# A change to a kernel

A Trainium2 kernel in raw Bass. Each change is traced through the code before it is run; then its result is given, and at the end why.

## The inputs

From the reference program:

~~~python
kernel_name = 'mk_seq_postln_d2_jaxref_r4_7ae0bc'
~~~

The reference program's inputs, by name, type and shape:

~~~text
L0_attn_x: float32 [2, 1024, 512]
L0_attn_cos: float32 [1024, 32]
L0_attn_sin: float32 [1024, 32]
L0_attn_Wq: float32 [512, 512]
L0_attn_Wk: float32 [512, 512]
L0_attn_Wv: float32 [512, 512]
L0_attn_Wo: float32 [512, 512]
L0_ffn_gate_up_packed: int32 [2816, 64]
L0_ffn_gate_up_scales: float16 [4, 2816]
L0_ffn_down_packed: int32 [512, 176]
L0_ffn_down_scales: float16 [11, 512]
L1_attn_Wq: float32 [32, 512]
L1_attn_Wk: float32 [32, 512]
L1_attn_Wog: float32 [512, 512]
L1_attn_Wig: float32 [512, 512]
L1_attn_Wo: float32 [512, 512]
L1_attn_g_norm_w: float32 [512]
L1_ffn_router_weight: float32 [512]
L1_ffn_router_bias: float32 [1]
L1_ffn_w1: float32 [512, 2048]
L1_ffn_b1: float32 [2048]
L1_ffn_w2: float32 [2048, 512]
L1_ffn_b2: float32 [512]
~~~

## The kernel

This version passes the check below. Parts that the changes do not touch are left out, as marked.

~~~python
from contextlib import ExitStack
import concourse.bass as bass
from concourse import mybir
F32 = mybir.dt.float32
F32R = mybir.dt.float32r
F16 = mybir.dt.float16
I32 = mybir.dt.int32
U16 = mybir.dt.uint16
ALU = mybir.AluOpType
ACT = mybir.ActivationFunctionType
AX = mybir.AxisListType
ds = bass.ds
P = 128
NB = 2
T = 1024
C = 512
KC = C // P
BLK = 512
TB = BLK // P
NBLK = NB * T // BLK
# ... lines 21 to 53 left out
class Constants:
    def __init__(self, nc, ctx):
        def sb(name, shape, dt=F32):
            return ctx.enter_context(nc.sbuf_tensor(name, shape, dt))
        self.ident = sb("ident", [P, P])
        self.ones = sb("ones", [P, P])
        self.before = sb("before", [P, P])
# ... lines 61 to 95 left out
class Carried:
    def __init__(self, nc, ctx):
# ... lines 98 to 100 left out
        ctx.enter_context(nc.sbuf_tensor("arena", [P, size // 4], F32))
        self.ps = ctx.enter_context(nc.psum_tensor("ps", [P, 8, 512], F32))
        put = self.put
# ... lines 104 to 117 left out
    def put(self, name, shape, at, dt=F32):
        return self.nc.alloc_sbuf_tensor_at(name, shape, dt, offset=self.at + int(at * 1024))
def linear_attention(nc, x_in, xT, wT, gu_packed, gu_scales, dn_packed, dn_scales, dn_parts, carried, const):
    ctx, sems = ExitStack(), []
    ctx.callback(clear_semaphores, nc, sems)
    with ctx:
        def sb(name, shape, dt=F32):
            return ctx.enter_context(nc.sbuf_tensor(name, shape, dt))
# ... lines 126 to 128 left out
        put = carried.put
# ... lines 130 to 170 left out
        ps = carried.ps
        KV, SMALL, PROJ, GROUP, ROWS_T = 0, 1, 4, 4, 0
# ... lines 173 to 433 left out
        def _(dve):
# ... lines 435 to 469 left out
            def kv_blocks(b):
# ... lines 471 to 475 left out
                dve.tensor_tensor(kv[b][:, :, :].rearrange("p g (h e) -> p g h e", e=DH),
                                  sums[:, :, 0:DH].unsqueeze(2).to_broadcast([P, KC, HG, DH]),
                                  mask.unsqueeze(1).to_broadcast([P, KC, HG, DH]), ALU.mult).then_inc(s_kvb, 1)
                dve.tensor_tensor(k_sum[b][:, :, PAD:PAD + SEL], sums[:, :, DH:DH + 1].to_broadcast([P, KC, HG]),
                                  mask[:, :, 0].unsqueeze(1).to_broadcast([P, KC, HG]), ALU.mult).then_inc(s_ks, 1)
# ... lines 481 to 492 left out
            def normalised(b, h, g):
                dve.wait_ge(s_bc, 2 * b + h + 1)
                dve.tensor_tensor(q[b][h][:, g, :], ps[:, GROUP + g, :], q[b][h][:, g, :], ALU.mult).then_inc(s_qs, 1)
# ... lines 496 to 501 left out
            def residual(b, t):
# ... lines 503 to 507 left out
                dve.tensor_tensor(r, ps[:, Y_BANK[b][t], :], r, ALU.add).then_inc(s_r, 1)
            def statistics(b, t):
# ... lines 510 to 517 left out
                dve.tensor_scalar(var[t % 2][:, :], mv[mv_of(b, t)][:, 1:2], LN_EPS, None, ALU.add).then_inc(s_var, 1)
# ... lines 519 to 526 left out
            dve.tensor_scalar(shift[:, :], lane[:, :], -1.0, 28.0, ALU.mult, ALU.add).then_inc(s_shift, 1)
# ... lines 528 to 611 left out
        def _(pool):
# ... lines 613 to 623 left out
            for i in range(NB * NT - 1):
# ... lines 625 to 631 left out
                pool.tensor_tensor(scale[:, :], var[i % 2][:, :], const.minus_half[:, 0:1], ALU.pow).then_inc(s_rstd, 1)
                if i < NB * NT - 2:
                    pool.wait_ge(s_rstd, i + 1)
                    pool.tensor_scalar(off[i % 2][:, :], mv[t % 3][:, 0:1], scale[:, :], -1.0, ALU.mult, ALU.mult).then_inc(s_shf, 1)
        @block.tensor
        def _(pe):
            def warm_up(count):
                pe.wait_ge(const.steps, 1)
                for _ in range(count):
                    pe.matmul(ps[:, 3, 0:P], const.ones[:, :], const.ones[:, :], start=True, stop=True)
            def tile_kv(b, n, weights=(WK, WV)):
                i = NT * b + n
                h, t = n // TB, n % TB
                bank = PROJ + 2 * (n % 2)
# ... lines 646 to 706 left out
            def normalisers(b, h):
# ... lines 708 to 713 left out
                for t in range(TB):
                    for g in range(KC):
                        ins = pe.matmul(ps[g * DH:(g + 1) * DH, SMALL, 0:P], k_sum[b][:, g, PAD - SEL * t:PAD - SEL * t + DH],
                                        q[b][h][:, g, t * P:(t + 1) * P], start=(t == 0), stop=(t == TB - 1), skip_group_check=True)
# ... lines 718 to 753 left out
            def transpose_rows(c):
# ... lines 755 to 757 left out
                for t in range(TB):
                    ins = pe.transpose(ps[:, ROWS_T, t * P:(t + 1) * P], x[0][:, t, c * P:(c + 1) * P], const.ident[:, :])
# ... lines 760 to 799 left out
class FinishRows:
    def __init__(self, nc, x, y, junk, const, sb, sem):
        self.x, self.y, self.junk, self.const = x, y, junk, const
        self.ss = sb("ss", [P, TB])
        self.ms = sb("fms", [P, TB])
# ... lines 805 to 811 left out
        self.s_ss = sem("squares_summed")
        self.s_ms = sem("mean_square_ready")
# ... lines 814 to 820 left out
    def take(self, act, b, t, y, s_dn):
        act.wait_ge(s_dn, IT * (b + 1))
        act.wait_ge(self.s_r, TB * b)
        act.activation(self.y[:, t, :], y, ACT.Copy).then_inc(self.s_ye, 1)
    def squares(self, act, b, tiles):
        act.wait_ge(self.s_ye, TB * (b + 1))
        act.wait_ge(self.s_ms, b)
        for t in tiles:
            act.wait_ge(self.s_ss, TB * b + t)
            act.activation(self.junk[:, :], self.y[:, t, :], ACT.Square, accum_out=self.ss[:, t:t + 1]).then_inc(self.s_ss, 1)
    def mean_square(self, dve, b):
        dve.wait_ge(self.s_ss, TB * b + TB)
        dve.tensor_scalar(self.ms[:, :], self.ss[:, :], 1.0 / C, RMS_EPS, ALU.mult, ALU.add).then_inc(self.s_ms, 1)
    def inverse_rms(self, pool, b):
        pool.wait_ge(self.s_ms, b + 1)
        pool.tensor_tensor(self.rms[:, :], self.ms[:, :], self.const.minus_half[:, :], ALU.pow).then_inc(self.s_rms, 1)
    def residual(self, dve, b, t):
# ... lines 838 to 840 left out
        dve.scalar_tensor_tensor(out=x[:, t, :], in0=self.y[:, t, :], scalar=self.rms[:, t:t + 1], in1=x[:, t, :],
                                 op0=ALU.mult, op1=ALU.add).then_inc(self.s_r, 1)
# ... lines 843 to 848 left out
    def variance(self, dve, b):
# ... lines 850 to 854 left out
        dve.tensor_scalar(self.var[:, :], self.mv[:, :, 1], LN_EPS, None, ALU.add).then_inc(self.s_var, 1)
    def inverse_std(self, pool, b):
        pool.wait_ge(self.s_var, b + 1)
        pool.tensor_tensor(self.rstd[:, :], self.var[:, :], self.const.minus_half[:, :], ALU.pow).then_inc(self.s_rstd, 1)
# ... lines 859 to 865 left out
    def normalise(self, dve, b, t):
# ... lines 867 to 869 left out
        dve.tensor_scalar(x[:, t, :], x[:, t, :], self.mv[:, t, 0:1], self.rstd[:, t:t + 1], ALU.subtract,
                          ALU.mult).then_inc(self.s_out, 1)
HALF = 64
DK = 32
DOWN = 2
GLA_EPS = 1e-5
# ... lines 876 to 879 left out
def feed_forward_to_end(nc, carried, dn_packed, dn_parts, wqkT, wogT, wigT, woT, norm_w, router_w, router_b, x3, score,
                        w1, b1, w2, b2, pairs, out, const):
    ctx, sems = ExitStack(), []
    ctx.callback(nc.clear_and_free_semaphores, sems)
    with ctx:
        def sb(name, shape, dt=F32):
            return ctx.enter_context(nc.sbuf_tensor(name, shape, dt))
# ... lines 887 to 891 left out
        REP = P // DK
        w_cols = [P, C, C, C]
        put = carried.put
# ... lines 895 to 918 left out
        p_lo = put("p_lo", [P, KC, BLK], 176, F32R)
        q_state = put("q_state", [P, TB, REP, DK], 72)
        k_end = put("k_end", [P, TB, DK], 74)
# ... lines 922 to 928 stand in the diff
        soft = put("soft", [P, TB, REP, DK], 194)
        decay = put("decay", [P, 4, TB, DK], 196)
        qx, qs, kx, ks = (put(name, [P, TB, DK], 198 + i / 2) for i, name in enumerate(("qx", "qs", "kx", "ks")))
        k_pair = put("k_pair", [P, TB, 2, DK], 200)
        q_pair = put("q_pair", [P, TB, 2, DK], 201)
# ... lines 934 to 942 left out
        dec = sb("dec", [P, TB])
        ms = sb("ms", [P, TB])
# ... lines 945 to 985 left out
        p_st = put("p_st", [P, 2, 6], 150 + 4 / 8)
        p_mv = [put(f"p_mv{i}", [P, 2, 2], 150 + (5 + i) / 8) for i in range(2)]
        p_var = [put(f"p_var{i}", [P, 2], 150 + (7 + i) / 8) for i in range(2)]
# ... lines 989 to 995 stand in the diff
        LATE_Y = 1
        s_nw = sem("norm_w_loaded")
        s_w = [sem(f"gw_loaded{i}") for i in range(NW)]
# ... lines 999 to 1021 left out
        s_ftt = sem("features_transposed")
        s_pt = sem("pairs_taken")
        s_qt = sem("queries_taken")
        s_a = sem("scores_done")
        s_at = sem("scores_masked")
        s_su = sem("state_update_done")
        s_s = sem("state_ready")
        s_two = sem("two_chunks_done")
        s_pz = sem("pair_rows_zeroed")
        s_o = sem("o_done")
# ... lines 1032 to 1034 left out
        s_ss = sem("o_squares_summed")
# ... lines 1036 to 1039 left out
        s_sg = sem("gsilu_done")
# ... lines 1041 to 1045 left out
        s_ms = sem("gmean_square_ready")
# ... lines 1047 to 1084 left out
        s_sb = sem("scores_taken")
        s_cnt = sem("counted")
# ... lines 1087 to 1120 left out
        rows = FinishRows(nc, x, y_sb, f_junk, const, sb, sem)
        block = ctx.enter_context(nc.Block())
        LAST = NBLK - 1
# ... lines 1124 to 1132 left out
        def qk_bank(n):
            return F if n else FG
        def token_bank(n):
            return TOK if n else FG + 1
        def tokens(n):
            if n == 0:
                return first_tokens[:, :, :]
            return ps[:, token_bank(n), :].rearrange("p (t f) -> p t f", t=TB)[:, :, 0:2 * DK]
        def gate_bank(n, m):
            return (0, 1, 2, AS)[m] if n == 0 else (Y, 0, Y, 1)[m]
        def out_at(n, j):
            return (3 + j % 2, slice((j // 2) * P, (j // 2 + 1) * P)) if n == 0 else (j, slice(0, P))
        def out_chunks(n):
            if n == 0:
                return ps[:, 3:5, 0:2 * P].rearrange("p a (h c) -> p h a c", c=P)
# ... lines 1148 to 1155 stand in the diff
            return FG + c if k <= NBLK + 1 else F
        NPL = NB * NT8 // 2
        NPB = NPL // NB
        PLAIN_0 = 2
# ... lines 1160 to 1171 left out
        def _(sp):
# ... lines 1173 to 1186 left out
            sp.dma_start(w_raw[WQK][:, :, 0:2 * DK], wqkT).then_inc(s_w[WQK], 16)
            sp.dma_start(w_raw[WQK][:, :, 2 * DK:P], wqkT).then_inc(s_w[WQK], 16)
# ... lines 1189 to 1199 left out
            sp.dma_start(rw_sb[:, :], router_w.to_broadcast([P, C])).then_inc(s_rw, 16)
            def chunk(n):
                kind, i = chunks[n]
                if n == 0:
# ... lines 1204 to 1210 stand in the diff
            def store(n):
                for t in range(TB):
                    sp.wait_ge(s_out, TB * n + t + 1)
                    sp.dma_start(x3[TB * n + t, :, :], x[n][:, t, :]).then_inc(s_sto[n], 16)
# ... lines 1215 to 1246 left out
        def _(act):
            def weight_high(i):
                act.wait_ge(s_w[i], 32 if i == WQK else 16)
                act.activation(w_hi[i][:, :, :], w_raw[i][:, :, :], ACT.Copy).then_inc(s_wh, 1)
            def x_high(k, c):
                act.wait_ge(s_tp, KC * (k - 1) + c + 1)
                act.activation(xt_hi[k % 2][:, c, :], ps[:, x_bank(k, c), :], ACT.Copy).then_inc(s_xth, 1)
            def down_values(j):
# ... lines 1255 to 1257 left out
                act.activation(dn_val[:, j - DN_SLOTS, :], nib[j - DN_SLOTS][:, :].bitcast(F16)[:, 1:2 * C:2], ACT.Copy,
                               scale=FP16_UNBIAS).then_inc(s_dv, 1)
            def first_group(b, j, part):
# ... lines 1261 to 1266 left out
                act.activation(acc[part][u // 2 % 2][:, :], ps[:, FG, :], ACT.Copy, scale=gu_scale[:, part * IT + j, 0:1]).then_inc(s_g0, 1)
# ... lines 1268 to 1273 left out
            def f_high(k):
                act.wait_ge(s_h, k + 1)
                act.wait_ge(s_dn, max(0, k - HS + 1))
                act.activation(f_hi[k % HS][:, :], f_sg[k % 2][:, :], ACT.Copy).then_inc(s_hh, 1)
            def take_qk(n):
                act.wait_ge(s_qk, n + 1)
                act.wait_ge(s_sum, n)
                act.activation(qk_f[:, :], ps[:, qk_bank(n), :], ACT.Copy).then_inc(s_qkf, 1)
            def take_first_tokens():
                act.wait_ge(s_tok, 1)
                act.activation(first_tokens[:, :, :], ps[:, token_bank(0), :].rearrange("p (t f) -> p t f", t=TB)[:, :, 0:2 * DK],
                               ACT.Copy).then_inc(s_tkc, 1)
            def exponentials(n):
                act.wait_ge(s_qx, n + 1)
                act.activation(kx[:, :, :], tokens(n)[:, :, DK:2 * DK], ACT.Exp, scale=-1.0).then_inc(s_ke, 1)
                act.activation(qx[:, :, :], qx[:, :, :], ACT.Exp).then_inc(s_qe, 1)
            def softplus(n):
# ... lines 1291 to 1294 left out
                act.activation(soft[:, :, :, :], kx[:, :, :].unsqueeze(2).to_broadcast([P, TB, REP, DK]), ACT.Ln, bias=1.0).then_inc(s_sp, 1)
            def decays(n):
                act.wait_ge(s_sum, n + 1)
                act.wait_ge(s_s, TB * n)
                act.activation(decay[:, :, :, :].rearrange("p a t d -> p (a t d)"), ps[:, qk_bank(n), :], ACT.Exp, scale=-1.0)
                act.activation(grow[:, :, :].rearrange("p t d -> p (t d)"), ps[:, qk_bank(n), 0:P], ACT.Exp)
                act.activation(dec[:, :], ps[:, token_bank(n), D_COL:D_COL + TB], ACT.Exp, scale=-1.0).then_inc(s_dec, 1)
            def take_pairs(n, t):
                i = TB * n + t
                act.wait_ge(s_ftt, i + 1)
                if n:
# ... lines 1306 to 1318 stand in the diff
                act.wait_ge(s_go, KC * n)
                act.wait_ge(s_of, TB * n)
                act.activation(chunks_of_tile(n, o_hi[:, :, t * P:(t + 1) * P]), out_chunks(n), ACT.Copy).then_inc(s_oh, 1)
            def silu(n, m):
# ... lines 1323 to 1326 left out
                elif m >= 2:
                    act.wait_ge(s_ss, TB * n + TB)
                act.activation(sg[m][:, :], ps[:, gate_bank(n, m), :], ACT.Silu).then_inc(s_sg, 1)
            def fold_norm_w(chunks_of_c):
                act.wait_ge(s_nw, 16)
                act.wait_ge(s_w[WO], 16)
                for c in chunks_of_c:
                    act.activation(w_hi[WO][:, c, :], w_raw[WO][:, c, :], ACT.Copy, scale=nw[:, c:c + 1]).then_inc(s_fold, 1)
            def p_high(n, m):
                act.wait_ge(s_p, KC * n + m + 1)
                act.wait_ge(s_y, TB * n)
                act.activation(p_hi[:, m, :], sg[m][:, :], ACT.Copy).then_inc(s_ph, 1)
            def upper_half(n):
# ... lines 1340 to 1353 left out
                act.activation(m_hi[n][:, :, :], raw(n), ACT.Copy).then_inc(m_wh, 1)
# ... lines 1355 to 1358 left out
            def take_scores(b, bank):
                act.wait_ge(s_bc, b + 1)
                act.activation(scores[b][:, :].rearrange("p (a n) -> p a n", a=2), ps[:, bank:bank + 2, :], ACT.Copy).then_inc(s_sb, 1)
            def selected_high(b):
                for c in range(KC):
                    act.wait_ge(m_tp, KC * b + c + 1)
                    act.activation(mxt_hi[:, c, :], ps[:, H + c, :], ACT.Copy).then_inc(m_xth, 1)
            for b in range(NBLK):
                for j in range(IT):
# ... lines 1368 to 1389 left out
                    else:
                        act.activation(late_y[:, :], ps[:, LATE_Y, :], ACT.Copy).then_inc(s_ly, 1)
# ... lines 1392 to 1409 left out
            for n in range(NBLK):
# ... lines 1411 to 1454 left out
                if n == 2:
                    take_scores(0, BC)
# ... lines 1457 to 1467 left out
            for b in range(NB):
                if b:
                    selected_high(b)
                for j in range(FT + 1):
                    if j < FT:
# ... lines 1473 to 1479 left out
                        act.activation(h_hi[j % HS][:, :], h[j % 2][:, :], ACT.Copy).then_inc(m_hh, 1)
# ... lines 1481 to 1489 left out
            for t in range(TB - 1):
# ... lines 1491 to 1493 left out
                act.activation(m_shift[:, t:t + 1], m_neg[:, t:t + 1], ACT.Copy, scale=m_rstd[:, t:t + 1]).then_inc(m_sf, 1)
# ... lines 1495 to 1498 left out
        def _(dve):
# ... lines 1500 to 1508 left out
            def late_rows(u):
                r = x[LAST][:, TB - 1, :]
                if u == 12:
                    r = x[LAST][:, TB - 2, :]
                    dve.tensor_scalar(r, r, carried.last_mv[:, 0:1], carried.last_rstd[:, :], ALU.subtract, ALU.mult).then_inc(s_late, 1)
                elif u == 9:
                    dve.wait_ge(s_ly, 1)
                    dve.tensor_tensor(r, late_y[:, :], r, ALU.add).then_inc(s_late, 1)
# ... lines 1517 to 1519 left out
                elif u == 11:
# ... lines 1521 to 1524 left out
                    dve.tensor_scalar(carried.late_var[:, :], carried.late_mv[:, 1:2], LN_EPS, None, ALU.add).then_inc(s_late, 1)
                elif u == 15:
                    dve.wait_ge(s_lrstd, 1)
                    dve.tensor_scalar(r, r, carried.late_mv[:, 0:1], carried.late_rstd[:, :], ALU.subtract, ALU.mult).then_inc(s_late, 1)
# ... lines 1529 to 1533 left out
            def groups(b, j, part):
                u = unit(b, j, part)
                a = acc[part][u // 2 % 2]
                for c in range(1, KC):
# ... lines 1538 to 1542 left out
                    dve.scalar_tensor_tensor(out=a[:, :], in0=ps[:, FG + c, :], scalar=gu_scale[:, part * IT + j, c:c + 1],
                                             in1=a[:, :], op0=ALU.mult, op1=ALU.add).then_inc(s_acc, 1)
# ... lines 1545 to 1547 left out
            def folded_low(chunks_of_c):
                for c in chunks_of_c:
                    dve.wait_ge(s_fold, c + 1)
                    ins = dve.scalar_tensor_tensor(out=w_lo[WO][:, c, :], in0=w_raw[WO][:, c, :], scalar=nw[:, c:c + 1],
                                                   in1=w_hi[WO][:, c, :].bitcast(F32), op0=ALU.mult, op1=ALU.subtract)
                if c == KC - 1:
                    ins.then_inc(s_wl, 1)
            def q_shift(n):
# ... lines 1556 to 1559 left out
                dve.tensor_reduce(q_max[:, :], tokens(n)[:, :, 0:DK], AX.X, ALU.max).then_inc(s_qm, 1)
                dve.wait_ge(s_qm, n + 1)
                dve.tensor_tensor(qx[:, :, :], tokens(n)[:, :, 0:DK], q_max[:, :].unsqueeze(2).to_broadcast([P, TB, DK]),
                                  ALU.subtract).then_inc(s_qx, 1)
            def k_plus_one(n):
                dve.wait_ge(s_ke, n + 1)
                dve.tensor_scalar(kx[:, :, :], kx[:, :, :], 1.0, None, ALU.add).then_inc(s_k1, 1)
# ... lines 1567 to 1572 left out
            def q_normalise(n):
                dve.wait_ge(s_qe, n + 1)
                dve.tensor_reduce(q_sum[:, :], qx[:, :, :], AX.X, ALU.add).then_inc(s_qn, 1)
# ... lines 1576 to 1578 left out
                dve.tensor_tensor(qs[:, :, :], qx[:, :, :], q_inv[:, :].unsqueeze(2).to_broadcast([P, TB, DK]), ALU.mult).then_inc(s_qn, 1)
            def softmax_and_sigmoid(n):
                q_shift(n)
                k_sigmoid(n)
                q_normalise(n)
            def copies(v):
                return v.unsqueeze(2).to_broadcast([P, TB, REP, DK])
# ... lines 1586 to 1592 stand in the diff
                for a in range(2):
                    half = slice(a * HALF, (a + 1) * HALF)
                    dve.tensor_tensor(q_pair[half, :, a, :], qs[half, :, :], decay[half, 0, :, :], ALU.mult)
            def query_copies(n):
                dve.tensor_tensor(q_state[:, :, :, :], copies(qs[:, :, :]), copies(decay[:, 2, :, :]), ALU.mult)
            def key_copies(n):
                dve.tensor_tensor(k_end[:, :, :], ks[:, :, :], decay[:, 3, :, :], ALU.mult).then_inc(s_ft, 1)
# ... lines 1600 to 1604 left out
            def mask(n, t):
                i = TB * n + t
                dve.wait_ge(s_a, i + 1)
                if i >= 2:
                    dve.wait_ge(s_o, i - 1)
# ... lines 1610 to 1624 stand in the diff
                dve.tensor_tensor(chunks_of_tile(n, o_lo[:, :, t * P:(t + 1) * P]), out_chunks(n),
                                  chunks_of_tile(n, o_hi[:, :, t * P:(t + 1) * P].bitcast(F32)), ALU.subtract).then_inc(s_ol, 1)
# ... lines 1627 to 1633 stand in the diff
                dve.wait_ge(s_of, TB * n + TB)
                dve.tensor_tensor(sg[m][:, :], sg[m][:, :], o_f[:, m, :], ALU.mult).then_inc(s_p, 1)
            def third_p_low(n):
                dve.wait_ge(s_ph, KC * n + 4)
# ... lines 1638 to 1642 left out
            def residual(n, t):
# ... lines 1644 to 1647 left out
                dve.scalar_tensor_tensor(out=x[n][:, t, :], in0=ps[:, y_bank(n, t), :], scalar=rms[n % 2][:, t:t + 1], in1=x[n][:, t, :],
                                         op0=ALU.mult, op1=ALU.add).then_inc(s_r, 1)
# ... lines 1650 to 1652 left out
            def variance(n):
# ... lines 1654 to 1658 left out
                dve.tensor_scalar(var[:, :], mv[:, :, 1], LN_EPS, None, ALU.add).then_inc(s_var, 1)
            def normalise(n):
                dve.wait_ge(s_rstd, n + 1)
                for t in range(TB):
                    dve.tensor_scalar(x[n][:, t, :], x[n][:, t, :], mv[:, t, 0:1], rstd[:, t:t + 1], ALU.subtract,
                                      ALU.mult).then_inc(s_out, 1)
            def router(n):
# ... lines 1666 to 1672 left out
                for t in range(TB):
                    dve.wait_ge(s_dot, TB * n + t)
                    dve.tensor_tensor_reduce(out=router_junk[:, :], in0=x[n][:, t, :], in1=rw_sb[:, :], scale=1.0, scalar=0.0,
                                             op0=ALU.mult, op1=ALU.add, accum_out=dot[:, t:t + 1]).then_inc(s_dot, 1)
                dve.wait_ge(s_dot, TB * n + TB)
                dve.tensor_scalar(score[:, TB + TB * n:TB + TB * (n + 1)], dot[:, :], rb_sb[:, 0:1], None, ALU.add).then_inc(s_sc, 1)
# ... lines 1679 to 1681 left out
            def diagonals(b):
# ... lines 1683 to 1689 left out
                dve.tensor_tensor(diag[b][:, :, :], const.ident[:, :].unsqueeze(1).to_broadcast([P, NT8, P]),
                                  routed[:, tiles].unsqueeze(2).to_broadcast([P, NT8, P]), ALU.mult).then_inc(s_diag, 1)
            def rank(b, t):
                k = (3 * NT8 - 1) * b + max(0, 3 * t - 1)
                s_t = routed[:, NT8 * b + t:NT8 * b + t + 1]
                if t == 0:
                    dve.wait_ge(s_sb, b + 1)
# ... lines 1697 to 1702 left out
                for a, (lo, hi, op) in enumerate(todo):
                    dve.tensor_scalar(junk[:, lo:hi], scores[b][:, lo:hi], s_t, None, op, ALU.add,
# ... lines 1705 to 1708 left out
                dve.scalar_tensor_tensor(out=junk_own[:, :], in0=scores[b][:, t * P:(t + 1) * P], scalar=s_t, in1=const.before[:, :],
                                         op0=ALU.is_equal, op1=ALU.mult, accum_out=counts[:, 2, t:t + 1]).then_inc(s_cnt, 1)
                k += 1
                dve.wait_ge(s_cnt, k)
                dve.scalar_tensor_tensor(out=row[b][:, t:t + 1], in0=counts[:, 0, t:t + 1], scalar=counts[:, 1, t:t + 1],
                                         in1=counts[:, 2, t:t + 1], op0=ALU.add, op1=ALU.add).then_inc(s_row, 1)
# ... lines 1715 to 1718 left out
            def plain_statistics(k):
# ... lines 1720 to 1729 left out
                dve.tensor_scalar(p_var[k % 2][:, :], p_mv[k % 2][:, :, 1], LN_EPS / 4, None, ALU.add).then_inc(s_pvar, 1)
            def plain_normalise(k):
                dve.wait_ge(s_prstd, k + 1)
                w = m_raw[k % SLOTS]
                for t in range(2):
                    dve.tensor_scalar(w[:, t, :], w[:, t, :], p_mv[k % 2][:, t, 0:1], p_rstd[k % 2][:, t:t + 1], ALU.subtract,
                                      ALU.mult).then_inc(s_pout, 1)
            def selected_residual(b):
                dve.wait_ge(m_tp, KC * b + KC)
                for t in range(TB):
                    dve.tensor_scalar(xsel[b][:, t, :], xsel[b][:, t, :], 2.0, None, ALU.mult).then_inc(m_b2, 1)
                for t in range(TB):
                    dve.wait_ge(m_b2, 2 * TB * b + t + 1)
                    dve.scalar_tensor_tensor(out=xsel[b][:, t, :], in0=b2_sb[:, :], scalar=sel[b][:, t, 1:2], in1=xsel[b][:, t, :],
                                             op0=ALU.mult, op1=ALU.add).then_inc(m_b2, 1)
            def add_outputs(b):
                for t in range(TB):
                    dve.wait_ge(m_yt, TB * b + t + 1)
                    dve.wait_ge(m_b2, 2 * TB * b + TB + t + 1)
                    dve.scalar_tensor_tensor(out=xsel[b][:, t, :], in0=ps[:, MY + t, :], scalar=sel[b][:, t, 1:2], in1=xsel[b][:, t, :],
                                             op0=ALU.mult, op1=ALU.add).then_inc(m_r, 1)
# ... lines 1751 to 1753 left out
            def finish_selected(t):
# ... lines 1755 to 1757 left out
                dve.scalar_tensor_tensor(out=x_, in0=ps[:, MY + t, :], scalar=sel[1][:, t, 1:2], in1=x_, op0=ALU.mult, op1=ALU.add).then_inc(m_r, 1)
# ... lines 1759 to 1766 left out
                dve.tensor_scalar(m_var[:, t:t + 1], m_mv[:, t, 1:2], LN_EPS, None, ALU.add).then_inc(m_vr, 1)
                if t < TB - 1:
                    dve.tensor_scalar(m_neg[:, t:t + 1], m_mv[:, t, 0:1], -1.0, None, ALU.mult).then_inc(m_ng, 1)
            def normalise_selected(t):
                x_ = xsel[1][:, t, :]
                dve.wait_ge(m_rs, t + 2)
                dve.tensor_scalar(x_, x_, m_mv[:, t, 0:1], m_rstd[:, t:t + 1], ALU.subtract, ALU.mult).then_inc(m_out, 1)
# ... lines 1774 to 1932 left out
        def _(pool):
            def join_o(n, t):
# ... lines 1935 to 1938 left out
                pool.tensor_tensor(o_f[:, :, tile], o_hi[:, :, tile].bitcast(F32), o_lo[:, :, tile].bitcast(F32), ALU.add).then_inc(s_of, 1)
            def sum_squares(n, t):
# ... lines 1941 to 1943 left out
                if i >= 2:
                    pool.wait_ge(s_ss, i - 1)
                pool.tensor_tensor(q[:, :, :], o_f[:, :, t * P:(t + 1) * P], o_f[:, :, t * P:(t + 1) * P], ALU.mult).then_inc(s_osq, 1)
                pool.wait_ge(s_osq, i + 1)
                pool.tensor_tensor(q[:, 0:2, :], q[:, 0:2, :], q[:, 2:4, :], ALU.add).then_inc(s_osh, 1)
                pool.wait_ge(s_osh, i + 1)
                pool.tensor_tensor(q[:, 0, :], q[:, 0, :], q[:, 1, :], ALU.add).then_inc(s_osc, 1)
            def inverse_rms(n):
                pool.wait_ge(s_ms, n + 1)
                if n >= 2:
                    pool.wait_ge(s_r, TB * (n - 1))
                pool.tensor_tensor(rms[n % 2][:, :], ms[:, :], const.minus_half[:, :], ALU.pow).then_inc(s_rms, 1)
            def inverse_std(n):
                pool.wait_ge(s_var, n + 1)
                pool.tensor_tensor(rstd[:, :], var[:, :], const.minus_half[:, :], ALU.pow).then_inc(s_rstd, 1)
# ... lines 1959 to 1975 left out
            def plain_rstd(k):
                pool.wait_ge(s_pvar, k + 1)
                pool.tensor_tensor(p_rstd[k % 2][:, :], p_var[k % 2][:, :], const.minus_half[:, 0:2], ALU.pow).then_inc(s_prstd, 1)
            def selected_rstd():
                pool.wait_ge(m_vr, 1)
                pool.tensor_tensor(m_rstd[:, :], m_var[:, :], const.minus_half[:, :], ALU.pow).then_inc(m_rs, 1)
# ... lines 1982 to 2012 left out
            def down_weights(j):
# ... lines 2014 to 2017 left out
                pool.tensor_tensor(dn_hi[:, j, :], dn_val[:, j % DN_SLOTS, :], scale_hi[i][:, :], ALU.mult).then_inc(s_dh, 1)
                pool.tensor_tensor(dn_lo[:, j, :], dn_val[:, j % DN_SLOTS, :], scale_lo[i][:, :], ALU.mult).then_inc(s_dl, 1)
            def product(k):
                pool.wait_ge(s_fsg, k + 1)
                pool.wait_ge(s_acc, 3 * (2 * k + 1) + 3)
                pool.tensor_tensor(f_sg[k % 2][:, :], f_sg[k % 2][:, :], acc[1][k % 2][:, :], ALU.mult).then_inc(s_h, 1)
# ... lines 2024 to 2027 left out
            for b in range(NBLK):
                for j in range(IT):
# ... lines 2030 to 2035 left out
                    if b == 0 and j == 5:
                        pool.wait_ge(s_late, 4)
                        pool.tensor_tensor(carried.late_rstd[:, :], carried.late_var[:, :], const.minus_half[:, 0:1], ALU.pow).then_inc(s_lrstd, 1)
                    if b and j == (ROWS_LAST if b == LAST else ROWS) + TB - 1:
                        rows.inverse_std(pool, b - 1)
            pool.wait_ge(s_ftt, 1)
            for u in range(2):
                pool.memset(pair_t[u][2 * DK:P, :, :], 0.0).then_inc(s_pz, 1)
# ... lines 2044 to 2094 left out
        def _(pe):
# ... lines 2096 to 2146 left out
            def transpose_x(k, c):
# ... lines 2148 to 2150 left out
                elif k > NBLK:
                    i = TB * (k - NBLK - 1) + c
                    pe.wait_ge(s_pt, i + 1)
                    pe.wait_ge(s_qt, i + 1)
                    if c == 0:
                        pe.wait_ge(rows.s_out, TB * (k - NBLK + 1))
                for t in range(TB):
                    ins = pe.transpose(ps[:, x_bank(k, c), t * P:(t + 1) * P], x[k % NBLK][:, t, c * P:(c + 1) * P], const.ident[:, :])
                ins.then_inc(s_tp, 1)
            def project_qk(n):
                pe.wait_ge(s_xtl, KC * (NBLK + n))
                pe.wait_ge(s_qt, TB * n)
                pe.wait_ge(s_pt, TB * n)
# ... lines 2164 to 2170 left out
            def outputs_left(i):
                pe.wait_ge(s_ol, i)
            def transpose_qk(n):
                pe.wait_ge(s_qkf, n + 1)
                outputs_left(TB * n)
                if n == 0:
                    bank_left(unit(LAST, FRONT_TOK, 1), 1)
                for t in range(TB):
                    ins = pe.transpose(ps[:, token_bank(n), t * P:(t + 1) * P], qk_f[:, t * P:(t + 1) * P], const.ident[:, :])
                ins.then_inc(s_tok, 1)
            def gate_sums(n):
# ... lines 2182 to 2185 left out
                for a, m in enumerate((const.within, const.to_half, const.upto, const.before)):
                    pe.matmul(ps[:, qk_bank(n), a * P:(a + 1) * P], m[:, :], soft[:, :, 0, :], start=True, stop=True)
                for t in range(TB):
                    ins = pe.matmul(ps[:, token_bank(n), D_COL + t:D_COL + t + 1], soft[:, t, :, :].rearrange("p r d -> p (r d)"),
                                    const.ones[:, 0:1], start=True, stop=True)
                ins.then_inc(s_sum, 1)
            def transpose_features(n, t):
                i = TB * n + t
                pe.wait_ge(s_ft, n + 1)
                pe.wait_ge(s_pt, i)
                pe.wait_ge(s_qt, i)
                if 0 < n < LAST:
                    pe.wait_ge(s_xtl, KC * (NBLK + n) + t)
                if i == 0:
                    pe.wait_ge(s_acc, 3 * unit(NBLK, 0, 0))
# ... lines 2201 to 2227 stand in the diff
            def outputs(n, t):
                i = TB * n + t
                first = n % 2 == 0 and t == 0
                pe.wait_ge(s_at, i + 1)
                outputs_left(i)
                if not first:
                    pe.wait_ge(s_qt, i + 1)
                    pe.wait_ge(s_s, i)
                if i == 0:
# ... lines 2237 to 2242 stand in the diff
                        ins = pe.matmul(ps[:, bank, cols], x[n][:, t, j * P:(j + 1) * P], at[t % 2][:, :], start=True, stop=first)
                    if not first:
                        if n == 0 and 2 in chunks_of_o:
                            pe.wait_ge(s_two, t)
# ... lines 2247 to 2261 stand in the diff
                    if m == 0:
                        pe.wait_ge(s_wl, 2)
# ... lines 2264 to 2270 stand in the diff
                elif m == 2:
                    pe.wait_ge(s_sg, k - 1)
                else:
                    outputs_left(TB * n + TB)
# ... lines 2275 to 2296 left out
                                         w_hi[WO][:, c, :], w_lo[WO][:, c, :], c == 0, c == KC - 1)
                if c == KC - 1:
                    ins.then_inc(s_y, 1)
            def out_bank_left(n, t):
# ... lines 2301 to 2311 stand in the diff
            def selected_transposes(b):
                pe.wait_ge(s_sel, 16 * TB * (b + 1))
                if b == 0:
                    outputs_left(TB * NBLK)
                    pe.wait_ge(s_s, TB * NBLK)
                    pe.wait_ge(s_ms, NBLK)
                for c in range(KC):
                    if b:
                        pe.wait_ge(m_g, FT * b - KC + c + 1)
                    for t in range(TB):
                        ins = pe.transpose(ps[:, H + c, t * P:(t + 1) * P], xsel[b][:, t, c * P:(c + 1) * P], const.ident[:, :])
# ... lines 2323 to 2335 left out
            def down(b, j):
# ... lines 2337 to 2341 left out
                if b == 0 and j == 0:
                    pe.wait_ge(s_sb, NB)
# ... lines 2344 to 2360 left out
                if j == FT - 1:
                    ins.then_inc(m_yt, 1)
            def broadcast_scores(b, bank):
# ... lines 2364 to 2370 stand in the diff
                    ins = pe.matmul(ps[:, bank + a, :], const.ones[:, :], diag[b][:, 4 * a:4 * a + 4, :].rearrange("p a n -> p (a n)"),
                                    start=True, stop=True)
                ins.then_inc(s_bc, 1)
# ... lines 2374 to 2402 left out
            for n in range(NBLK):
                for t in range(TB):
                    if t == 0:
                        transpose_features(n, 0)
                    early = 2 if t == 0 else 0
# ... lines 2408 to 2414 stand in the diff
                    if 0 < n < LAST:
                        transpose_x(NBLK + n + 1, t)
                    if early and n:
# ... lines 2418 to 2451 left out
                if n == 2:
                    broadcast_scores(0, BC)
# ... lines 2454 to 2488 left out
def transformer_two_layers(nc, x, xT, wqT, wkT, wvT, woT, gu_packed, gu_scales, dn_packed, dn_scales,
# ... lines 2490 to 2497 left out
    with ExitStack() as ctx:
        const = Constants(nc, ctx)
        score = ctx.enter_context(nc.sbuf_tensor("score", [P, TB + NB * NT8], F32))
        carried = Carried(nc, ctx)
        linear_attention(nc, tiles(x), contracted(xT), [contracted(w) for w in (wkT, wvT, wqT, woT)],
                         gu_packed.rearrange("(k w) o -> w k o", w=P // NIB), gu_scales, dn_packed, dn_scales, dn_parts, carried, const)
        feed_forward_to_end(nc, carried, dn_packed, dn_parts,
                            contracted(wqkT), contracted(wogT), contracted(wigT), contracted(wo1T), norm_w, router_w, router_b, x3, score,
                            contracted(w1), b1, contracted(w2), b2, pairs, tiles(out), const)
# ... lines 2507 to 2544 left out
~~~

## The check

Each version is built for the chip and then run in the instruction-level simulator with its race detector on. The run must end, and the outputs must be finite and agree with the reference within bounds. A version can fail by a data race, a semaphore race, a deadlock, NaN or inf, wrong values, a read of memory that it has not written, or a refusal by the build. The simulator fills memory that was never written with NaN and refuses most reads of bytes that still belong to an earlier tile. The race detector takes semaphore waits and drains, with what follows from them, as order. Queue order serves between TensorE's matmuls and transposes, except in the row-tile case below; on another engine it does not order a compute instruction's write after an earlier compute instruction's read, whatever the distance. It also counts as data races, when nothing orders them, two engines on one PSUM bank and 32-partition quadrant, reads included; two matmuls from different row tiles of one tiling mode into one bank and quadrant; and two Pool instructions in which different Q7 cores both read or both write the same 16 partitions, the cores being counted from each operand's start partition. A wait on an engine's compute instruction covers its earlier compute instructions. Most reads of SBUF or PSUM bytes last written under another tensor's name are refused, padding included.

## Change 1, to the kernel above

~~~diff
--- before.py
+++ after.py
@@ -922,7 +922,7 @@
         pair_t = [put(f"pair_t{i}", [P, 2, P], 150 + i) for i in range(2)]
         q_rows = [put(f"q_rows{i}", [P, P], 148 + i / 2) for i in range(2)]
         at = [put(f"gat{i}", [P, P], 149 + i / 2) for i in range(2)]
-        state = [put(f"state{i}", [P, P], 104 + i / 2) for i in range(2)]
+        state = [put(f"state{i}", [P, P], 104 + i / 2) for i in range(TB)]
         sq = [put(f"o_squares{i}", [P, KC, P], at_) for i, at_ in enumerate((184, 102))]
         qk_f = put("qk_f", [P, BLK], 194)
         first_tokens = put("first_tokens", [P, TB, 2 * DK], 192)
@@ -989,7 +989,8 @@
         p_rstd = [put(f"p_rstd{i}", [P, 2], 150 + (9 + i) / 8) for i in range(2)]
         m_filler = sb("mfiller", [P, 1])
         ps = carried.ps
-        TOK, Y, F, AS, BC, OT = 3, 4, 5, 6, 6, 7
+        TOK, Y, F, AS, BC, UP = 3, 4, 5, 6, 6, 7
+        SQ_COL = 256
         D_COL = 128
         MY, H = 0, 4
         FY, FG = 0, 4
@@ -1148,8 +1149,8 @@
             return ps[:, 0:4, 0:P]
         def chunks_of_tile(n, tile):
             return tile.rearrange("p (h a) c -> p h a c", a=2) if n == 0 else tile
-        def feature_bank(n, t):
-            return OT if n == 0 and t == 0 else F
+        def square_bank(n):
+            return 2 if n else Y
         def y_bank(n, t):
             return 2 + t % 2 if n == LAST else Y
         def x_bank(k, c):
@@ -1204,7 +1205,7 @@
                     sp.wait_ge(s_sto[1], 16 * TB)
                     sp.wait_ge(s_dot, TB * 2)
                 elif n == 2:
-                    sp.wait_ge(s_su, TB * NBLK)
+                    sp.wait_ge(s_su, NBLK)
                 elif n >= SLOTS:
                     lower_done(sp, n - SLOTS)
                 sp.dma_start(raw(n), w1[:, :, 256 * i:256 * (i + 1)] if kind == W1 else w2[:, 2 * i:2 * i + 2, :]).then_inc(m_w[n % SLOTS], 16)
@@ -1306,13 +1307,13 @@
                     act.wait_ge(s_pl, KC * n - 2)
                 if i >= 2:
                     act.wait_ge(s_o, i - 1)
-                act.activation(pair_t[t % 2][0:2 * DK, :, :].rearrange("d a n -> d (a n)"), ps[0:2 * DK, feature_bank(n, t), 0:2 * P], ACT.Copy).then_inc(s_pt, 1)
+                act.activation(pair_t[t % 2][0:2 * DK, :, :].rearrange("d a n -> d (a n)"), ps[0:2 * DK, F, 0:2 * P], ACT.Copy).then_inc(s_pt, 1)
             def take_queries(n, t):
                 i = TB * n + t
                 act.wait_ge(s_ftt, i + 1)
                 if i >= 2:
                     act.wait_ge(s_o, i - 1)
-                act.activation(q_rows[t % 2][:, :], ps[:, feature_bank(n, t), 2 * P:3 * P], ACT.Copy).then_inc(s_qt, 1)
+                act.activation(q_rows[t % 2][:, :], ps[:, F, 2 * P:3 * P], ACT.Copy).then_inc(s_qt, 1)
             def o_high(n, t):
                 i = TB * n + t
                 act.wait_ge(s_o, i + 1)
@@ -1586,7 +1587,7 @@
             def key_pairs(n):
                 dve.wait_ge(s_dec, n + 1)
                 dve.wait_ge(s_qn, 3 * n + 3)
-                dve.wait_ge(s_su, TB * n)
+                dve.wait_ge(s_su, n)
                 dve.tensor_tensor(k_pair[:, :, 0, :], ks[:, :, :], grow[:, :, :], ALU.mult)
                 dve.tensor_tensor(k_pair[:, :, 1, :], ks[:, :, :], decay[:, 1, :, :], ALU.mult)
             def query_pairs(n):
@@ -1610,15 +1611,15 @@
                 dve.tensor_tensor(at[t % 2][:, :], ps[:, AS, P:2 * P], const.upto[:, :], ALU.mult).then_inc(s_at, 1)
             def next_state(n, t):
                 i = TB * n + t
-                dve.wait_ge(s_su, i + 1)
-                dve.wait_ge(s_a, i + 1)
-                dve.wait_ge(s_o, i)
+                new = ps[:, UP, t * P:(t + 1) * P]
+                dve.wait_ge(s_su, n + 1)
+                dve.wait_ge(s_o, max(0, i - TB + 2))
                 if n % 2 == 0 and t == 0:
-                    dve.tensor_copy(state[t % 2][:, :], ps[:, AS, 0:P]).then_inc(s_s, 1)
+                    dve.tensor_copy(state[0][:, :], new).then_inc(s_s, 1)
                 else:
                     dve.wait_ge(s_s, i)
-                    dve.scalar_tensor_tensor(out=state[t % 2][:, :], in0=state[1 - t % 2][:, :], scalar=dec[:, t:t + 1],
-                                             in1=ps[:, AS, 0:P], op0=ALU.mult, op1=ALU.add).then_inc(s_s, 1)
+                    dve.scalar_tensor_tensor(out=state[t][:, :], in0=state[t - 1][:, :], scalar=dec[:, t:t + 1],
+                                             in1=new, op0=ALU.mult, op1=ALU.add).then_inc(s_s, 1)
             def o_low(n, t):
                 i = TB * n + t
                 dve.wait_ge(s_oh, i + 1)
@@ -1627,7 +1628,7 @@
             def mean_square(n):
                 dve.wait_ge(s_ss, TB * n + TB)
                 dve.wait_ge(s_rms, n)
-                dve.tensor_scalar(ms[:, :], ps[:, OT, 0:TB], 1.0 / C, GLA_EPS, ALU.mult, ALU.add).then_inc(s_ms, 1)
+                dve.tensor_scalar(ms[:, :], ps[:, square_bank(n), SQ_COL:SQ_COL + TB], 1.0 / C, GLA_EPS, ALU.mult, ALU.add).then_inc(s_ms, 1)
             def gated(n, m):
                 k = KC * n + m
                 dve.wait_ge(s_sg, k + 1)
@@ -2201,27 +2202,27 @@
                     pe.wait_ge(s_xtl, KC * (NBLK + 1))
                 elif i == 1:
                     pe.wait_ge(rows.s_ye, TB * NBLK)
-                F = feature_bank(n, t)
                 pe.transpose(ps[0:2 * DK, F, 0:P], k_pair[:, t, :, :].rearrange("p a d -> p (a d)"), const.ident[:, :])
                 pe.transpose(ps[0:2 * DK, F, P:2 * P], q_pair[:, t, :, :].rearrange("p a d -> p (a d)"), const.ident[:, :])
                 pe.transpose(ps[:, F, 2 * P:3 * P], q_state[:, t, :, :].rearrange("p r d -> p (r d)"), const.ident[:, :]).then_inc(s_ftt, 1)
-            def update(n, t):
-                i = TB * n + t
-                pe.wait_ge(s_s, i)
-                pe.wait_ge(s_at, i)
-                if n == 1 and t == 0:
-                    pe.wait_ge(s_sg, KC)
-                if n == LAST and t == 0:
+            def updates(n):
+                pe.wait_ge(s_s, TB * n)
+                if n == LAST:
                     pe.wait_ge(s_sb, 1)
-                for j in range(KC):
-                    ins = pe.matmul(ps[j * DK:(j + 1) * DK, AS, 0:P], k_end[:, t, :], x[n][:, t, j * P:(j + 1) * P],
-                                    start=True, stop=True, skip_group_check=True)
+                for t in range(TB):
+                    for j in range(KC):
+                        ins = pe.matmul(ps[j * DK:(j + 1) * DK, UP, t * P:(t + 1) * P], k_end[:, t, :], x[n][:, t, j * P:(j + 1) * P],
+                                        start=True, stop=True, skip_group_check=True)
                 ins.then_inc(s_su, 1)
             def scores(n, t):
                 i = TB * n + t
                 pe.wait_ge(s_pt, i + 1)
                 pe.wait_ge(s_at, i)
                 pe.wait_ge(s_dec, n + 1)
+                if n == 1 and t == 0:
+                    pe.wait_ge(s_sg, KC)
+                elif n == LAST and t == 0:
+                    pe.wait_ge(s_sb, 1)
                 if i < 2:
                     pe.wait_ge(s_pz, i + 1)
                 pe.matmul(ps[:, AS, P:2 * P], pair_t[t % 2][:, 0, :], pair_t[t % 2][:, 1, :], start=True, stop=True).then_inc(s_a, 1)
@@ -2237,6 +2238,7 @@
                     pe.wait_ge(rows.s_ye, TB * NBLK)
                 elif t == 0:
                     pe.wait_ge(s_sg, KC * n)
+                    pe.wait_ge(s_ms, n)
                 for chunks_of_o in ((0, 1), (2, 3)) if n == 0 else (range(KC),):
                     for j in chunks_of_o:
                         bank, cols = out_at(n, j)
@@ -2247,15 +2249,15 @@
                         for j in chunks_of_o:
                             bank, cols = out_at(n, j)
                             d = slice(j * DK, (j + 1) * DK)
-                            ins = pe.matmul(ps[:, bank, cols], state[1 - t % 2][d, :], q_rows[t % 2][d, :], start=False, stop=True)
+                            ins = pe.matmul(ps[:, bank, cols], state[(t - 1) % TB][d, :], q_rows[t % 2][d, :], start=False, stop=True)
                         if n == 0 and 0 in chunks_of_o:
                             ins.then_inc(s_two, 1)
                 ins.then_inc(s_o, 1)
             def total_squares(n, t):
                 i = TB * n + t
                 pe.wait_ge(s_osc, i + 1)
-                pe.wait_ge(s_ms, n)
-                pe.matmul(ps[:, OT, t:t + 1], sq[t % 2][:, 0, :], const.ones[:, 0:1], start=True, stop=True).then_inc(s_ss, 1)
+                outputs_left(min(i + 2, TB * n + TB))
+                pe.matmul(ps[:, square_bank(n), SQ_COL + t:SQ_COL + t + 1], sq[t % 2][:, 0, :], const.ones[:, 0:1], start=True, stop=True).then_inc(s_ss, 1)
             def gate_x(n, m, chunks_of_c=range(KC)):
                 k = KC * n + m
                 if n == 0:
@@ -2264,7 +2266,6 @@
                     if m < 3:
                         pe.wait_ge(rows.s_ye, TB * LAST + m + 1)
                     else:
-                        pe.wait_ge(s_s, TB)
                         pe.wait_ge(s_at, TB)
                 elif m == 0:
                     pe.wait_ge(s_r, TB * n)
@@ -2301,11 +2302,13 @@
                 i = TB * n + t
                 if n == 0 and t == 0:
                     pe.wait_ge(s_wl, 4)
+                    pe.wait_ge(s_ms, 1)
                 pe.wait_ge(s_r, max(i - 1, TB * n) if n == LAST else i)
                 if t == 0 and n < LAST:
                     pe.wait_ge(s_sg, KC * n + 3)
                 elif t == 0:
                     outputs_left(TB * NBLK)
+                    pe.wait_ge(s_ms, NBLK)
             def project_out(n, t):
                 out_bank_left(n, t)
                 project_chunks(n, t, range(KC))
@@ -2364,7 +2367,7 @@
                 pe.wait_ge(s_diag, b + 1)
                 if b == 0:
                     outputs_left(TB * LAST)
-                    pe.wait_ge(s_ms, LAST)
+                    pe.wait_ge(s_s, TB * LAST)
                 else:
                     pe.wait_ge(s_r, TB * NBLK)
                 for a in range(2):
@@ -2408,7 +2411,8 @@
                     if early and n:
                         out_bank_left(n - 1, 0)
                         project_chunks(n - 1, 0, range(early))
-                    update(n, t)
+                    if t == 0:
+                        updates(n)
                     if early and n == 0:
                         gate_x(0, 0, range(early))
                     scores(n, t)
~~~

### Trace

1. Hunks in order.
 - `state` grows from 2 to 4 tiles, at 104, 104.5, 105 and 105.5 KiB.
 - Bank 7 is renamed from OT to UP, and `SQ_COL = 256` appears.
 - `feature_bank` goes, so features always use F = 5. `square_bank` gives 4 for n = 0 and 2 otherwise.
 - SP chunk 2 waits `s_su` 4 instead of 16.
 - ACT reads features from F.
 - `key_pairs` waits `s_su` n.
 - `next_state` reads bank 7, column block t, with new waits.
 - `mean_square` reads the new square column.
 - `update` per tile becomes `updates` per block. `scores` takes over the `s_sg` and `s_sb` waits.
 - `outputs` gains an `s_ms` wait and reads `state[(t - 1) % TB]`.
 - `total_squares` waits on `s_ol`.
 - `gate_x` drops `s_s`.
 - `out_bank_left` gains `s_ms` waits.
 - `broadcast_scores` waits `s_s` 12.
 - The PE loop calls `updates(n)` at t = 0.

2. State slots. `next_state(n,t)` writes `state[t]`, last read on PE by output i-3 or an earlier one. It waits `s_o` ≥ i-2, which is exactly output i-3 complete. At i = 4 that is `s_o` ≥ 2, and output 1 read `state[0]`. At i = 7 it is `s_o` ≥ 5, and output 4 read `state[3]`. At i = 15 it is 13, for output 12. For t = 0 with odd n, `state[t - 1]` is `state[3]`, the previous block's last state. `outputs` waits `s_s` ≥ i before it reads.

3. Does DVE's own write to a state slot race with DVE's earlier read? `next_state(i)` rewrites what `next_state(i-3)` or an earlier one read, and `s_s` ≥ i covers that. The even-block copy lacks this wait. At n = 2 it waits `s_su` ≥ 3, and `updates(2)` itself waited `s_s` ≥ 8. Closed through PE.

4. Bank 7 contents. `updates` writes four 32-partition quadrants for each of four 128-column blocks, 512 columns in all. Each matmul has start=True and nothing accumulates. A start clears bits, not data (the Trainium skill's page on PSUM), so earlier columns survive.
 - Refill: `updates(n)` waits `s_s` 4n, so DVE has finished reading.
 - First use: `transpose_features(0,0)` waited `s_acc` and `s_xtl` 20, which cover the FG+3 and x-transpose readers.

5. Bank 7 and the score broadcast. `broadcast_scores(0, BC)` writes banks 6 and 7 at n = 2. It waits `s_s` 12, so all block 2 state reads are over, and `s_ol` 12, after every mask of block 2. `updates(3)` waits `s_sb` 1 before it writes bank 7, and `scores(3,0)` waits the same for bank 6. `selected_transposes` keeps `s_s` 16.

6. Bank 6 after the split. Gate 3 of block 0 uses AS and waits `s_at` 4. The dropped `s_s` guarded a read that has moved to bank 7. `scores(1,0)` now waits `s_sg` 4 itself. `next_state` no longer touches bank 6, so the missing `s_a` is harmless.

7. Features in bank 5 at i = 0. Earlier readers are `take_first_tokens` and the `D_COL` read in `decays(0)`. `s_dec` leads to `key_pairs`, then `s_ft`, then the PE wait. `s_acc` and `s_xtl` cover the groups and the transposed x. The `rows.s_ye` wait at i = 1 matches banks 0 to 3 as used by `gate_x` and `outputs`; no printed ACT read of bank 5 needs it. Feature 1 waits `s_pt` 1 and `s_qt` 1, so one bank suffices.

8. Is `k_pair` still protected when `s_su` ≥ n covers only `transpose_features(n-1,0)`? `key_pairs(n)` also waits `s_dec` n+1, which needs `s_sum` n+1 from PE. That follows `project_qk(n)`, which waits `s_pt` and `s_qt` ≥ 4n. Those imply feature tile 4n-1 was transposed. `k_pair`, `q_pair` and `q_state` are therefore free. `k_end` is covered by `s_su` n itself, and `dec` by `s_s` 4n in `decays`.

9. Squares for n = 0: bank 4, columns 256 to 259. Outputs use columns 0 to 255 of banks 3 and 4. A start in bank 4 clears bits between output groups, and each output pair restarts with start=True before its own accumulation. The collision is with ACT and DVE reading outputs in bank 4. `outputs_left(min(i + 2, TB * n + TB))` covers tile i+1. That is right if PE issues square i after output i+1 and before output i+2; the call sites are left out. The count fits that placement exactly.

10. Squares for n ≥ 1: bank 2. `outputs(n,0)` waits `s_ms` n, so `mean_square(n-1)` has been read before bank 2 is rewritten. Gates for n ≥ 1 use banks 4, 0, 4 and 1. The last block's y in bank 2 waits `s_ms` 4, and block 0's y in bank 4 waits `s_ms` 1.

11. Can the new `s_ms` waits hang? The passing code made `broadcast_scores` wait `s_ms` 3 at the end of PE's n = 2 pass. So square 11 is issued within that pass, and DVE reaches `mean_square(2)` without block 3's scores. The same loop shape gives `s_ms` 1 before n = 1. Removed `s_o` and `s_a` waits only loosen things.

12. SP chunk 2. `s_su` 16 used to imply that `update(3,3)`, and by PE order `transpose_features(3,3)`, was done. `s_su` 4 implies only `updates(3)` at t = 0. If slot 2 overlays only `k_end` (74 KiB), the new count is enough. If it also overlays `q_state` (72 to 74 KiB), the DMA could race with features (3,1) to (3,3), unless SP has already waited on `s_out` 12. The address of `m_raw` and SP's order are left out, so this stays open as the largest risk.

13. Bytes at 105 to 106 KiB. The printed tiles near there are `sq[1]` at 102 to 104 and the states. Other occupants are not printed. Each new state tile is written under its own name before it is read.

14. Weighing. Every printed reuse closes on a wait. The riskiest access is the square column beside outputs in bank 4, closed by `outputs_left(min(i + 2, TB * n + TB))`. The remaining doubt is chunk 2's weakened wait, which would show as a data race. The forecast is a pass.

Verdict before the run: it passes the check (chance of passing: 60 in 100).

### Result

The version failed with a data race.

~~~text
RaceCondition: Single-core race (core 0)
READ(q_state_2942) without proper synchronization with prior op WRITE(mw_raw2_3007) that updates mw_loaded2 to 16, but this READ only waited on mw_loaded2 >= 0 since its last clear or decrement (2 increments before that are not counted). The prior op is SDMA packets on HWDGE queue of SP (qSPDynamicHW) engines 0,1,2,3,4,5,6,7,8,9,10,11,12,13,14,15 (#166 on engine 0).
Prior Instruction I-3108 :  SP DMACopy wait:S[state_update_done]>=4 out=[dt.float32@mw_raw2_3007_set:[[1024, 128], [512, 2], [1, 512]]] in=[dt.float32@in_w2_set:[[512, 128], [65536, 2], [1, 512]]] queue=qSPDynamicHW mode=Copy oob_is_err=True cce_op=AluOpType.bypass single_packet=False ant_dge_precooked=True  update:S[mw_loaded2]+=16
Current Instruction I-10063 :  PE Matmult out=[dt.float32@ps_set+2816:[[4096, 128], [1, 128]]] in=[dt.float32@ident_set:[[128, 128], [1, 128]], dt.float32@q_state_2942_set+128:[[512, 128], [1, 128]]] start_tensor_calc=True stop_tensor_calc=True is_transpose=True tile_size=(128, 128) tile_position=(0, 0)  update:S[features_transposed]++1
~~~

## Trying a fix

Step 12 found it: the DMA into `mw_raw2` waits only `state_update_done` 4, while the transpose reads `q_state_2942` at +128, tile 1. SP must wait for the last feature transpose, `s_ftt` 16, which follows `updates(3)` on PE and so frees `k_end` too.

~~~diff
--- before.py
+++ after.py
@@ -1206,5 +1206,5 @@
                     sp.wait_ge(s_dot, TB * 2)
                 elif n == 2:
-                    sp.wait_ge(s_su, NBLK)
+                    sp.wait_ge(s_ftt, TB * NBLK)
                 elif n >= SLOTS:
                     lower_done(sp, n - SLOTS)
~~~

The sixteenth `s_ftt` increment is the last read of `q_state`, and PE reaches it after `updates(3)`. It needs nothing that the old `update(3, 3)` did not follow, so a deadlock is unlikely. The old count also implied `s_s` 15 and `s_at` 15; a left-out tile under slot 2 or a later SP transfer could have leaned on those. A second race in the moved squares or bank 7 could also show now. A pass is likelier. Chance of passing: 80 in 100.

The patched version passed the check.

The pass confirms that waiting for `s_ftt` 16 closes the overlap and that the feared second race did not show; the patched version was not run on a chip. The patch cures the fault, and gives up starting chunk 2's load right after `updates(3)`. That the last transpose follows `updates(3)` and stood before the old `update(3, 3)` rests on left-out call sites. No other printed place needs the mend.

## Why change 1 failed

A completion count covers only the work up to its increment; the Trainium skill's overview says engines synchronise only through semaphores. Before the change `sp.wait_ge(s_su, TB * NBLK)` covered the reads of `q_state` in `transpose_features`: the last `update` likely stood behind the last feature transpose on the PE queue. After it the count of 4 is complete at `updates(3)`, which PE issues at t = 0, and the message shows the transpose of tile 1 unordered with the DMA. On a chip the DMA could overwrite queries before they are transposed and give wrong values; not run.

The trace in hindsight. Step 12 named the exact place, reduced 16 to 4 correctly and then left the point open, and step 14 forecast a pass. The assumption unchecked was that SP might already have waited on a late `s_out`. What pointed the other way in print was the old count itself: 16 was the only wait in that branch, and the new count stands for a point at t = 0, likely before the last three `transpose_features` calls, whose call sites are left out. The address of `m_raw` is not printed, so before the run the overlap with `q_state` was likely rather than provable.

Step 14 calls the square column in bank 4 the riskiest access, although step 12 had called chunk 2's wait the largest risk; its "Every printed reuse closes on a wait" does not reach chunk 2.

Step 11 treats the old `s_ms` 3 wait as proof that the new waits cannot hang, though the DVE order is left out; it shows only that the order was feasible at n = 2. Step 9 rests on call sites not printed. The runs reported neither as a fault, and the patched version passed.

To carry over. When an increment moves from once per tile to once per block, list for every waiter what the old last increment implied through queue order, such as the transposes issued before it, and check that each such read or write that the waiter depends on is still covered by some wait.
